# A change to a kernel

A Trainium2 kernel in raw Bass. Each change is traced through the code before it is run; then its result is given, and at the end why.

## The inputs

From the reference program:

~~~python
kernel_name = 'mk_flamingo_gated_d1_seqx_r4_a3a7af'
~~~

The reference program's inputs, by name, type and shape:

~~~text
x: float32 [16, 256, 256]
ctx_1024: float32 [16, 256, 256]
g_xattn: float32 [1]
g_ffn: float32 [1]
L0_xattn_wq: float32 [256, 256]
L0_xattn_wk: float32 [256, 256]
L0_xattn_wv: float32 [256, 256]
L0_ffn_Wg: float32 [8, 256]
L0_ffn_W1: float32 [8, 704, 256]
L0_ffn_W2: float32 [8, 704, 256]
L0_ffn_W3: float32 [8, 256, 704]
~~~

## The kernel

This version passes the check below. Parts that the changes do not touch are left out, as marked.

~~~python
from contextlib import ExitStack
import numpy as np
import concourse.bass as bass
from concourse import mybir
ALU = mybir.AluOpType
ACT = mybir.ActivationFunctionType
F32 = mybir.dt.float32
BF16 = mybir.dt.bfloat16
F16 = mybir.dt.float16
I32 = mybir.dt.int32
U32 = mybir.dt.uint32
AX_X = mybir.AxisListType.X
P = 128
EPS = 1e-5
TOP_K = 2
ONE = 1 << 23
XN_EXP = 11
def gated_cross_attention_and_experts(nc, x, ctxT, g_xattn, g_ffn, wqT, wkT, wv, WgT, W1T, W2T, W3T, out):
    B, S, D = x.shape
    E = WgT.shape[1]
    H = W3T.shape[0]
    T = B * S
    KD = D // P
    KT = S // P
    NT = T // P
    KH, KF = 6, 4
# ... lines 27 to 29 left out
    ROW = D + 16
    W_AT, ID_AT = D, D + E
    RING = 8
    REGION = T + P
    MOE_TILES = (TOP_K * T + E * (P - 1)) // P
    BANK = 512
    ARENA = 6656
    PLAN = 5120
    assert S == KT * P and D == KD * P and KT == 2 and KD == 2 and E == 8 and HB <= BANK and B % 2 == 0
    assert sum(HC) == H and KF * P <= BANK and RING % 2 == 0
# ... lines 40 to 45 stand in the diff
    out_v = out[0:T].rearrange("(b t p) d -> b p t d", p=P, t=KT)
    W1_v = W1T.rearrange("(c p) (e h) -> p c e h", p=P, e=E)
    W2_v = W2T.rearrange("(c p) (e h) -> p c e h", p=P, e=E)
    W3_v = W3T[0:KF * P].rearrange("(k p) e d -> p k e d", p=P)
    W3_w = W3T[KF * P:H].rearrange("(k p) e d -> p k e d", p=HL)
    xs = nc.dram_tensor("rows_by_expert", (E * REGION, ROW), F32, kind="Internal").ap()
    with ExitStack() as ctx:
        def sb(name, shape, dt=F32):
            return ctx.enter_context(nc.sbuf_tensor(name, shape, dt))
        def sem(name):
            return ctx.enter_context(nc.semaphore(name))
        psum = ctx.enter_context(nc.psum_tensor("psum", [P, 8, BANK], F32))
        bank = [psum[:, i, :] for i in range(8)]
        arena = ctx.enter_context(nc.sbuf_tensor("arena", [P, ARENA], F32))
        def carve(at, shape, rows=P):
# ... lines 61 to 67 left out
        w1 = [sb(f"w1_{n}", [P, KD, E * H], F16) for n in ("hi", "lo")]
        w2 = [sb(f"w2_{n}", [P, KD, E * H], F16) for n in ("hi", "lo")]
        w3 = [sb(f"w3_{n}", [P, KH, E * D], F16) for n in ("hi", "lo")]
        wg = [sb(f"wg_{n}", [P, KD, E], F16) for n in ("hi", "lo")]
        w12_in = sb("w12_in", [P, 2, KD, H])
# ... lines 73 to 79 stand in the diff
        wk_t = carve(5632, [KD, D])
        wv_s = sb("wv_s", [P, KD, D])
        wg_s = sb("wg_s", [P, KD, E])
        qk = sb("qk", [P, KD, D])
        ident = sb("ident", [P, P])
        ident16 = sb("ident16", [P, P], F16)
        ones_f = sb("ones_f", [P, P])
        before = sb("before", [P, P], BF16)
        ones = sb("ones", [P, P], BF16)
        neg_half = sb("neg_half", [P, 4])
        iota_e = sb("iota_e", [P, E])
        region_of = sb("region_of", [P, E])
        token = sb("token", [P, NT], I32)
# ... lines 93 to 96 left out
        tanh_g = sb("tanh_g", [P, 2])
        xa = sb("xa", [P, RING * KT, D])
        xn2r = sb("xn2r", [P, 2, KT, ROW])
        xn2f = carve(0, [KT, D])
        ctx_s = carve(1024, [2, KD, S])
        stats = sb("stats", [P, 2, 4, 6])
# ... lines 103 to 108 stand in the diff
        v_s = carve(4096, [2, KT, D])
# ... lines 110 to 123 stand in the diff
        place = sb("place", [P, KT, E])
        placed = sb("placed", [P, KT, TOP_K, E])
        slot_i = sb("slot_i", [P, 2, KT * TOP_K], I32)
        cnt = sb("cnt", [P, E])
        cnt_i = sb("cnt_i", [P, E], I32)
# ... lines 129 to 148 left out
        at = 2 * ROW + 2 * D
# ... lines 150 to 171 left out
        s_sq = sem("s_sq")
        s_ssq = sem("s_ssq")
        s_half = sem("s_half")
        s_scale = sem("s_scale")
        s_hi12 = sem("s_hi12")
        s_hi3 = sem("s_hi3")
        s_lo12 = sem("s_lo12")
        s_lo3 = sem("s_lo3")
        s_wg = sem("s_wg")
# ... lines 181 to 186 stand in the diff
        s_st1 = sem("s_st1")
        s_st2 = sem("s_st2")
        s_mv = sem("s_mv")
        s_ve = sem("s_ve")
        s_rstd = sem("s_rstd")
        s_xn1 = sem("s_xn1")
        s_xn2 = sem("s_xn2")
        s_t1 = sem("s_t1")
        s_t1_copied = sem("s_t1_copied")
        s_z = sem("s_z")
        s_z_copied = sem("s_z_copied")
        s_v = sem("s_v")
        s_v_copied = sem("s_v_copied")
        s_sc = sem("s_sc")
        s_max = sem("s_max")
# ... lines 202 to 208 stand in the diff
        s_t2 = sem("s_t2")
        s_t2_copied = sem("s_t2_copied")
        s_rt = sem("s_rt")
# ... lines 212 to 218 stand in the diff
        s_seen = sem("s_seen")
        s_rank = sem("s_rank")
        s_place = sem("s_place")
        s_placed = sem("s_placed")
        s_slot = sem("s_slot")
        s_scat = [sem(f"s_scat{k}") for k in range(2)]
# ... lines 225 to 250 left out
        t1_ps = bank[0].rearrange("p (c s) -> p c s", c=KD)
        z_ps = bank[1].rearrange("p (c s) -> p c s", c=KD)
        v_ps = bank[2].rearrange("p (t d) -> p t d", t=KT)
        sc_ps = bank[3].rearrange("p (t s) -> p t s", t=KT)
        pt_ps = bank[4].rearrange("p (t s) -> p t s", t=KT)
        o_ps = bank[5].rearrange("p (t d) -> p t d", t=KT)
        t2_ps = bank[6].bitcast(F16).rearrange("p (h c s) -> p h c s", h=2, c=KD)
        rt_ps = bank[7][:, 0:KT * E]
        rank_ps = bank[7][:, 64:64 + KT * E]
        cnt_ps = bank[7][:, 128:128 + E]
        ssq_ps = bank[7][:, 192:194]
# ... lines 262 to 266 left out
        def at_least(eng, s, v):
            if not (isinstance(v, int) and v <= 0):
                eng.wait_ge(s, v)
        def wait_alone(eng, s, v):
            if not (isinstance(v, int) and v <= 0):
                if not isinstance(v, int):
                    v = eng.to_reg(v)
                eng.wait_ge(s_const, CONSTS)
                eng.wait_ge(s, v)
        def x_at(i, k):
            return KT * (2 * (i % (RING // 2)) + k)
        def over_batches(eng, step):
            def peeled(n):
                step(n, n // 2, n % 2, lambda m: 0 <= m < B)
            for n in range(-2, 4):
                peeled(n)
# ... lines 283 to 299 stand in the diff
        @block.sync
        def _(sp):
            def load_x(m, i, k):
                at_least(sp, s_st1, m - 1)
                at_least(sp, s_x2st[k], 16 * (i - RING // 2 + 1))
                row = x_v[bass.ds(m, 1)].rearrange("a p t d -> (a p) t d")
                sp.dma_start(xa[:, bass.ds(x_at(i, k), KT), :], row).then_inc(s_x[k], 16)
            def load_ctx(m, k):
                at_least(sp, s_v, m - 1)
                row = ctx_v[bass.ds(m, 1)].rearrange("a p c s -> (a p) c s")
                sp.dma_start(ctx_s[:, k], row).then_inc(s_ctx[k], 16)
            def load_w12(m, e, k):
                at_least(sp, s_lo12, m - 1)
                src = (W1_v, W2_v)[k][:, :, bass.ds(e, 1), :].rearrange("p c e h -> p c (e h)")
                sp.dma_start(w12_in[:, k], src).then_inc(s_w12[k], 16)
            def load_w3(e):
                at_least(sp, s_lo3, e)
                sp.dma_start(w3_in[:, 0:KF, :], W3_v[:, :, bass.ds(e, 1), :].rearrange("p k e d -> p k (e d)")).then_inc(s_w3, 16)
                sp.dma_start(w3_in[0:HL, KF:KH, :], W3_w[:, :, bass.ds(e, 1), :].rearrange("p k e d -> p k (e d)")).then_inc(s_w3, 16)
            load_x(0, 0, 0)
            sp.dma_start(wq_t, wqT.rearrange("(c p) d -> p c d", p=P)).then_inc(s_w, 16)
            sp.dma_start(wk_t, wkT.rearrange("(c p) d -> p c d", p=P)).then_inc(s_w, 16)
            load_ctx(0, 0)
            sp.dma_start(wv_s[:], wv.rearrange("(c p) d -> p c d", p=P)).then_inc(s_w, 16)
            load_x(1, 0, 1)
            sp.dma_start(wg_s[:], WgT.rearrange("(c p) e -> p c e", p=P)).then_inc(s_w, 16)
            with nc.allow_non_contiguous_dma(reason="one gate to every partition"):
                sp.dma_start(gates[:, 0:1], g_xattn.rearrange("(a n) -> a n", a=1).to_broadcast([P, 1])).then_inc(s_gate, 16)
                sp.dma_start(gates[:, 1:2], g_ffn.rearrange("(a n) -> a n", a=1).to_broadcast([P, 1])).then_inc(s_gate, 16)
# ... lines 329 to 349 stand in the diff
                sp.dma_start(xs[bass.ds(at, P), :], zrow[:]).then_inc(s_pad, 16)
            for k in range(2):
                sp.wait_ge(s_scat[k], 16 * KT * TOP_K * (B // 2))
            sp.wait_ge(s_pad, 16 * E)
            sp.wait_ge(s_map, 1)
            def load_rows(i, k):
                at_least(sp, s_xgt, i - 1)
                at_least(sp, s_meta, i - 1)
                at = sp.value_load(row_i[0:1, bass.ds(i, 1)], min_val=0, max_val=E * REGION - P)
                sp.dma_start(xg[:, k, :], xs[bass.ds(at, P), :]).then_inc(s_xg[k], 16)
# ... lines 360 to 368 left out
            for k in range(2):
                sp.wait_ge(s_add[k], 16 * ((MOE_TILES + 1 - k) // 2))
        @block.gpsimd
        def _(pool):
            pool.memset(ident[:], 0.0).then_inc(s_pool, 1)
            pool.memset(ones[:], 1.0).then_inc(s_pool, 1)
# ... lines 375 to 390 left out
            pool.tensor_copy(ident16[:], ident[:])
            pool.iota(token[:], [[P, NT]], base=0, channel_multiplier=1)
            pool.iota(iota_e[:], [[1, E]], base=0, channel_multiplier=0, allow_small_or_imprecise_dtypes=True)
            pool.iota(region_of[:], [[REGION, E]], base=0, channel_multiplier=0, allow_small_or_imprecise_dtypes=True)
# ... lines 395 to 423 stand in the diff
            pool.wait_ge(s_dummy, 16)
            def add_rows(i, j, k):
                if k == 0:
                    if not (isinstance(i, int) and i == 0):
# ... lines 428 to 431 left out
                pool.indirect_dma_start(
                    out=out[:, :], out_offset=bass.IndirectOffsetOnAxis(ap=id_s[:, k:k + 1], axis=0),
                    in_=y_s[:, k, :], in_offset=None, compute_op=ALU.add).then_inc(s_add[k], 16)
# ... lines 435 to 442 left out
        def _(act):
            act.wait_ge(s_gate, 32)
            act.activation(tanh_g[:], gates[:], ACT.Tanh).then_inc(s_tanh, 1)
            act.wait_ge(s_qk, 1)
            act.activation(qk[:], z_ps, ACT.Copy).then_inc(s_qk_copied, 1)
            act.wait_ge(s_w, 64)
            act.activation(wg[0][:].bitcast(BF16), wg_s[:], ACT.Square,
# ... lines 450 to 461 stand in the diff
                                         accum_out=ssq[:, 0:1])
                    if k == 1:
                        wait_alone(act, s_w3, 32 * i + 32)
# ... lines 465 to 496 stand in the diff
                if on(i):
                    act.wait_ge(s_g, i + 1)
                    at_least(act, s_hmul, i)
                    act.activation(act_g, g_ps, ACT.Silu, scale=g_unscale[:, bass.ds(i, 1)]).then_inc(s_silu, 1)
                if on(i - 1):
                    act.wait_ge(s_ht, i)
                    act.activation(hid_t[0][:, 0:KF, :], ht_ps[0], ACT.Copy).then_inc(s_ht_a, 1)
                    act.activation(hid_t[0][0:HL, KF:KH, :], ht_ps[1], ACT.Copy).then_inc(s_ht_a, 1)
# ... lines 505 to 508 left out
                    act.activation(y_s[:, 1 - k, :], y_ps, ACT.Copy, scale=y_scale[:, 1 - k:2 - k]).then_inc(s_y_copied, 1)
            over_moe_tiles(act, moe_step)
        @block.tensor
        def _(pe):
# ... lines 513 to 520 left out
            pe.wait_ge(s_sq, 1)
            pe.matmul(ssq_ps[:, 0:1], ones_f[:], ssq[:, 0:1], start=True, stop=True).then_inc(s_ssq, 1)
# ... lines 523 to 527 left out
            def product(dst, left, right):
                for t in range(2):
                    for c in range(2):
                        ins = pe.matmul(dst[:, t, :], left[:, c, t * P:(t + 1) * P], right[:, c, :],
                                        start=(c == 0), stop=(c == 1))
                return ins
            def step(n, i, k, on):
                if on(n):
                    pe.wait_ge(s_ctx[k], 16 * i + 16)
                    at_least(pe, s_z_copied, n)
# ... lines 538 to 564 stand in the diff
                            for c in range(KD):
# ... lines 566 to 581 stand in the diff
                    turn(t1_ps, xn1[:, 1 - k], KT, KD).then_inc(s_t1, 1)
            over_batches(pe, step)
            pe.wait_ge(s_seen, B)
            pe.wait_ge(s_place, B)
            pe.matmul(cnt_ps, ones[:], seen[:, 0, 0, :], start=True, stop=True).then_inc(s_cnt, 1)
            pe.wait_ge(s_lo12, 2 * E)
            pe.wait_ge(s_lo3, E)
# ... lines 589 to 604 left out
            def moe_step(i, j, k, on):
                if on(i):
# ... lines 607 to 609 left out
                    to_hidden(g_ps, w1, e, k).then_inc(s_g, 1)
                if on(i - 1):
                    pe.wait_ge(s_h, i)
                    at_least(pe, s_ht_b, 2 * i - 2)
                    for c in range(KH):
                        dst = ht_ps[0][:, c, :] if c < KF else ht_ps[1][:, c - KF, :]
# ... lines 616 to 620 left out
                if on(i):
                    at_least(pe, s_hmul, i)
                    to_hidden(u_ps, w2, e, k).then_inc(s_u, 1)
                if on(i - 1):
# ... lines 625 to 627 left out
                    for q, (h_part, w_part) in enumerate(PARTS):
                        for c in range(KH):
                            ins = pe.matmul(y_ps, hid_t[h_part][0:HC[c], c, :], w3[w_part][0:HC[c], c, bass.ds(e1 * D, D)],
                                            start=(q == 0 and c == 0), stop=(q == 2 and c == KH - 1))
                    ins.then_inc(s_y, 1)
            over_moe_tiles(pe, moe_step)
        @block.vector
# ... lines 635 to 734 stand in the diff
                    dve.wait_ge(s_place, m + 1)
                    for c in range(TOP_K):
                        ins = dve.tensor_tensor(placed[:, :, c, :], hot[:, :, c, :], place[:], ALU.mult)
# ... lines 738 to 775 stand in the diff
                plan[0] += 1
                ins.then_inc(s_plan, 1)
                dve.wait_ge(s_plan, plan[0])
            dve.wait_ge(s_cnt, 1)
# ... lines 780 to 795 left out
            link(dve.tensor_tensor(tile_row, tile_row, tile_off, ALU.add))
            link(dve.tensor_scalar(is_over, iota_i[:], tile_end[:, E - 1:E], None, ALU.is_ge))
            link(dve.tensor_scalar(tile_off[0:1], tile_row[0:1], -float(P), pad_f[0:1, E - 1:E], ALU.mult, ALU.add))
            link(dve.tensor_tensor(tile_off[0:1], tile_off[0:1], is_over[0:1], ALU.mult))
# ... lines 800 to 805 stand in the diff
                                   iota_e[:].unsqueeze(1).to_broadcast([P, MOE_TILES, E]), ALU.is_equal))
            link(dve.tensor_tensor(past_n, is_past, w_unscale[:, 0, :].bitcast(F32).unsqueeze(1).to_broadcast([P, MOE_TILES, E]), ALU.mult))
            dve.tensor_reduce(g_unscale[:], past_n, AX_X, ALU.add).then_inc(s_map, 1)
            link(dve.tensor_tensor(y_unscale[:], is_past, unscale_y[:].unsqueeze(1).to_broadcast([P, MOE_TILES, E]), ALU.mult))
            def take_rows(i, k):
                dve.wait_ge(s_xgt, i + 1)
                dve.tensor_copy(xg_t[:, k], xgt_ps).then_inc(s_xgt_copied, 1)
                dve.tensor_tensor(wsel[:, k], xg[:, k, W_AT:W_AT + E],
                                  y_unscale[:, bass.ds(i, 1), :].rearrange("p a e -> p (a e)"), ALU.mult).then_inc(s_wsel, 1)
                dve.wait_ge(s_wsel, i + 1)
                dve.tensor_reduce(wsum[:, k:k + 1], wsel[:, k], AX_X, ALU.add)
            def moe_step(i, j, k, on):
                if on(i - 1):
                    for h in range(2):
                        dve.wait_ge(s_ht_a, 2 * i - 1 + h)
                        rows, cols = (P, slice(0, KF)) if h == 0 else (HL, slice(KF, KH))
                        dve.tensor_tensor(hid_t[1][0:rows, cols, :], ht_ps[h], hid_t[0][0:rows, cols, :], ALU.subtract).then_inc(s_ht_b, 1)
                if on(i + 1):
                    take_rows(i + 1, 1 - k)
                if on(i):
# ... lines 826 to 828 left out
                    dve.tensor_tensor(hid, u_ps, act_g, ALU.mult).then_inc(s_hmul, 1)
# ... lines 830 to 835 left out
                    dve.tensor_scalar(h_exp[:], h_cap[:].bitcast(I32), 255 * ONE, None, ALU.bitwise_and).then_inc(s_hexp, 1)
                    dve.wait_ge(s_hexp, i + 1)
                    dve.tensor_scalar(h_scale[:], h_exp[:], -1.0, 268.0 * ONE, ALU.mult, ALU.add)
                    dve.tensor_scalar(h_unscale[:], h_exp[:], -14.0 * ONE, None, ALU.add).then_inc(s_hscale, 1)
                    dve.wait_ge(s_hscale, i + 1)
                    dve.tensor_scalar(hid, hid, h_scale[:].bitcast(F32), None, ALU.mult).then_inc(s_h, 1)
# ... lines 842 to 875 left out
~~~

## The check

Each version is built for the chip and then run in the instruction-level simulator with its race detector on. The run must end, and the outputs must be finite and agree with the reference within bounds. A version can fail by a data race, a semaphore race, a deadlock, NaN or inf, wrong values, a read of memory that it has not written, or a refusal by the build. The simulator fills memory that was never written with NaN and refuses most reads of bytes that still belong to an earlier tile.

## Change 1, to the kernel above

~~~diff
--- before.py
+++ after.py
@@ -40,6 +40,7 @@
     assert E * 2 == B
     PARTS = [(0, 0), (1, 0), (0, 1)]
     CONSTS = 2
+    UNROLL = 4
     ch = [sum(HC[:c]) for c in range(KH)]
     x_v = x.rearrange("b (t p) d -> b p t d", p=P)
     ctx_v = ctxT.rearrange("b (c p) s -> b p c s", p=P)
@@ -73,7 +74,8 @@
         w3_in = sb("w3_in", [P, KH, D])
         ssq = sb("ssq", [P, 2])
         rt_unscale = sb("rt_unscale", [P, 1], I32)
-        half_exp = sb("half_exp", [P, 2], I32)
+        rt_half = sb("rt_half", [P, 1], I32)
+        halves = sb("halves", [P, 3, E], I32)
         w_scale = sb("w_scale", [P, 2], I32)
         w_unscale = sb("w_unscale", [P, 3, E], I32)
         wq_t = carve(5120, [KD, D])
@@ -103,6 +105,8 @@
         mv = sb("mv", [P, 2, 4, 2])
         var_eps = sb("var_eps", [P, 2, 4])
         rstd = sb("rstd", [P, 2, 4])
+        neg_mean = sb("neg_mean", [P, 2, 4])
+        shift = sb("shift", [P, 2, 4])
         xn1 = carve(2048, [2, KT, D])
         xn1_t = carve(3072, [KD, S])
         z_s = carve(3584, [KD, S])
@@ -110,14 +114,11 @@
         nmax = sb("nmax", [P, 2, KT])
         probs = carve(5120, [KT, S])
         sums = sb("sums", [P, 2, KT])
-        rsum = sb("rsum", [P, KT])
         oscale = sb("oscale", [P, KT])
         probs_t = carve(5632, [KT, S])
         xn2_t = carve(6144, [512]).bitcast(F16).rearrange("p (h c s) -> p h c s", h=2, c=KD)
-        rscore = sb("rscore", [P, KT, E])
         top8 = sb("top8", [P, KT, 8])
         idx8 = sb("idx8", [P, KT, 8], U32)
-        idx_f = sb("idx_f", [P, KT, TOP_K])
         hot = sb("hot", [P, KT, TOP_K, E])
         mask = sb("mask", [P, KT, E], BF16)
         seen = sb("seen", [P, 2, 2, E], BF16)
@@ -181,6 +182,8 @@
         s_pool = sem("s_pool")
         s_x2st = [sem(f"s_x2st{k}") for k in range(2)]
         s_xf = sem("s_xf")
+        s_xh = sem("s_xh")
+        s_pow = sem("s_pow")
         s_dummy = sem("s_dummy")
         s_x = [sem(f"s_x{k}") for k in range(2)]
         s_ctx = [sem(f"s_ctx{k}") for k in range(2)]
@@ -202,7 +205,6 @@
         s_exp = sem("s_exp")
         s_pt = sem("s_pt")
         s_pt_copied = sem("s_pt_copied")
-        s_rsum = sem("s_rsum")
         s_oscale = sem("s_oscale")
         s_pv = sem("s_pv")
         s_x2 = sem("s_x2")
@@ -212,7 +214,6 @@
         s_rcopy = sem("s_rcopy")
         s_top = sem("s_top")
         s_idx = sem("s_idx")
-        s_idxf = sem("s_idxf")
         s_hot = sem("s_hot")
         s_mask = sem("s_mask")
         s_seen1 = sem("s_seen1")
@@ -283,17 +284,19 @@
             with eng.Fori(2, B // 2 - 1) as i:
                 for k in range(2):
                     step(2 * i + k, i, k, lambda m: True)
-            for n in range(B - 2, B + 2):
+            for n in range(B - 2, B + 3):
                 peeled(n)
-        def over_moe_tiles(eng, step):
+        def over_moe_tiles(eng, step, before=lambda i, n: None):
             def peeled(i):
+                before(i, 1)
                 step(i, i // 2, i % 2, lambda m: 0 <= m < MOE_TILES)
-            first, last = 4, MOE_TILES - 2 - MOE_TILES % 2
+            first, last = 4, (MOE_TILES - 1) // UNROLL * UNROLL
             for i in range(-1, first):
                 peeled(i)
-            with eng.Fori(first // 2, last // 2) as j:
-                for k in range(2):
-                    step(2 * j + k, j, k, lambda m: True)
+            with eng.Fori(first // UNROLL, last // UNROLL) as r:
+                before(UNROLL * r, UNROLL)
+                for u in range(UNROLL):
+                    step(UNROLL * r + u, UNROLL // 2 * r + u // 2, u % 2, lambda m: True)
             for i in range(last, MOE_TILES + 1):
                 peeled(i)
         block = ctx.enter_context(nc.Block())
@@ -329,21 +332,25 @@
             load_w12(0, 0, 0)
             sp.wait_ge(s_const, CONSTS)
             sp.dma_start(out[T:T + P, :], zrow[:, 0:D]).then_inc(s_dummy, 16)
-            def step(m, i, k, x_on=True, more=True):
-                if x_on:
-                    load_x(m + 2, i + 1, k)
-                if more:
-                    load_ctx(m + 1, 1 - k)
+            load_x(2, 1, 0)
+            load_x(3, 1, 1)
+            load_ctx(1, 1)
+            def step(m, i, k, on):
+                if on(m + 4):
+                    load_x(m + 4, i + 2, k)
+                if on(m + 2):
+                    load_ctx(m + 2, k)
+                if on(m + 1):
                     load_w12(m + 1, i + k, 1 - k)
                 if k == 0:
                     load_w3(i)
             for m in range(6):
-                step(m, m // 2, m % 2)
-            with sp.Fori(3, E - 1) as i:
+                step(m, m // 2, m % 2, lambda m: True)
+            with sp.Fori(3, B // 2 - 2) as i:
                 for k in range(2):
-                    step(2 * i + k, i, k)
-            for k in range(2):
-                step(B - 2 + k, E - 1, k, False, k == 0)
+                    step(2 * i + k, i, k, lambda m: True)
+            for m in range(B - 4, B):
+                step(m, m // 2, m % 2, lambda m: m < B)
             sp.wait_ge(s_pad_at, 1)
             for e in range(E):
                 at = sp.value_load(pad_i[0:1, e:e + 1], min_val=e * REGION, max_val=e * REGION + T)
@@ -395,29 +402,34 @@
             pool.iota(iota_i[:], [[1, MOE_TILES]], base=0, channel_multiplier=0,
                       allow_small_or_imprecise_dtypes=True).then_inc(s_const, CONSTS)
             def step(n, i, k, on):
-                a, b = (0 if on(n - 1) else 2), (4 if on(n + 2) else 2)
-                if a < b:
-                    wait_alone(pool, s_mv, n + 3)
-                if on(n - 1):
-                    ins = pool.tensor_scalar(var_eps[:, k, 0:2], mv[:, k, 0:2, 1], EPS, 2.0 ** (-2 * XN_EXP), ALU.add, ALU.mult)
-                if on(n + 2):
-                    ins = pool.tensor_scalar(var_eps[:, k, 2:4], mv[:, k, 2:4, 1], EPS, None, ALU.add)
-                if a < b:
-                    ins.then_inc(s_ve, 1)
-                    pool.wait_ge(s_ve, n + 3)
-                    pool.tensor_tensor(rstd[:, k, a:b], var_eps[:, k, a:b], neg_half[:, a:b], ALU.pow).then_inc(s_rstd, 1)
-                if on(n - 1):
-                    pool.wait_ge(s_xf, n)
-                    pool.tensor_tensor(xn2r[:, 1 - k, :, D // 2:D].bitcast(F16), xn2f,
-                                       xn2r[:, 1 - k, :, 0:D // 2].bitcast(F16), ALU.subtract).then_inc(s_xn2, 1)
-                if on(n - 2):
-                    wait_alone(pool, s_slot, n - 1)
+                if on(n - 2):
+                    pool.wait_ge(s_xh, n - 1)
+                    pool.wait_ge(s_xf, n - 1)
+                    pool.tensor_tensor(xn2r[:, k, :, D // 2:D].bitcast(F16), xn2f,
+                                       xn2r[:, k, :, 0:D // 2].bitcast(F16), ALU.subtract).then_inc(s_xn2, 1)
+                if on(n - 3):
+                    wait_alone(pool, s_slot, n - 2)
                     for t in range(KT):
                         for c in range(TOP_K):
                             col = t * TOP_K + c
                             pool.indirect_dma_start(
-                                out=xs[:, :], out_offset=bass.IndirectOffsetOnAxis(ap=slot_i[:, k, col:col + 1], axis=0),
-                                in_=xn2r[:, k, t, :], in_offset=None).then_inc(s_scat[k], 16)
+                                out=xs[:, :], out_offset=bass.IndirectOffsetOnAxis(ap=slot_i[:, 1 - k, col:col + 1], axis=0),
+                                in_=xn2r[:, 1 - k, t, :], in_offset=None).then_inc(s_scat[1 - k], 16)
+                a, b = (0 if on(n - 1) else 2), (4 if on(n + 2) else 2)
+                if a < b:
+                    if on(n):
+                        pool.wait_ge(s_xn1, n + 1)
+                    wait_alone(pool, s_mv, n + 3)
+                if on(n - 1):
+                    pool.tensor_scalar(var_eps[:, k, 0:2], mv[:, k, 0:2, 1], EPS, 2.0 ** (-2 * XN_EXP), ALU.add, ALU.mult)
+                if on(n + 2):
+                    pool.tensor_scalar(var_eps[:, k, 2:4], mv[:, k, 2:4, 1], EPS, None, ALU.add)
+                if a < b:
+                    pool.tensor_scalar(neg_mean[:, k, a:b], mv[:, k, a:b, 0], -1.0, None, ALU.mult).then_inc(s_ve, 1)
+                    pool.wait_ge(s_ve, n + 3)
+                    pool.tensor_tensor(rstd[:, k, a:b], var_eps[:, k, a:b], neg_half[:, a:b], ALU.pow).then_inc(s_pow, 1)
+                    pool.wait_ge(s_pow, n + 3)
+                    pool.tensor_tensor(shift[:, k, a:b], neg_mean[:, k, a:b], rstd[:, k, a:b], ALU.mult).then_inc(s_rstd, 1)
             over_batches(pool, step)
             for k in range(2):
                 pool.wait_ge(s_x2st[k], 16 * (B // 2))
@@ -450,12 +462,57 @@
                            accum_out=ssq[:, 0:1]).then_inc(s_sq, 1)
             act.wait_ge(s_scale, 1)
             act.activation(wg[0][:], wg_s[:], ACT.Copy, scale=w_scale[:, 0:1].bitcast(F32)).then_inc(s_wg, 1)
+            def norm(dst, at, t, col):
+                return act.activation(dst, xa[:, bass.ds(at + t, 1), :].rearrange("p a d -> p (a d)"), ACT.Identity,
+                                      scale=rstd[:, col[0], col[1] + t:col[1] + t + 1], bias=shift[:, col[0], col[1] + t:col[1] + t + 1])
             def step(n, i, k, on):
+                if on(n - 2) or on(n + 1):
+                    wait_alone(act, s_rstd, n + 2)
+                if on(n - 2):
+                    if not (isinstance(n, int) and n < 3):
+                        wait_alone(act, s_xn2, n - 2)
+                    for t in range(KT):
+                        ins = norm(xn2f[:, t, :], x_at(i - 1, k), t, (1 - k, 0))
+                    ins.then_inc(s_xf, 1)
                 if on(n):
                     act.wait_ge(s_z, n + 1)
                     act.activation(z_s, z_ps, ACT.Copy).then_inc(s_z_copied, 1)
+                if on(n + 1):
+                    if not (isinstance(n, int) and n < 1):
+                        wait_alone(act, s_t1, n)
+                    for t in range(KT):
+                        ins = norm(xn1[:, 1 - k, t, :], x_at(i + k, 1 - k), t, (1 - k, 2))
+                    ins.then_inc(s_xn1, 1)
+                if on(n):
                     act.wait_ge(s_v, n + 1)
-                    act.activation(v_s[:, k], v_ps, ACT.Copy).then_inc(s_v_copied, 1)
+                    act.activation(v_s[:, k], v_ps, ACT.Copy, scale=tanh_g[:, 0:1]).then_inc(s_v_copied, 1)
+                if on(n - 1):
+                    act.wait_ge(s_pt, n)
+                    act.activation(probs_t, pt_ps, ACT.Copy).then_inc(s_pt_copied, 1)
+                    wait_alone(act, s_scale, n + 1)
+                    e = i - 1 + k
+                    act.activation((w1, w2)[1 - k][0][:, :, bass.ds(e * H, H)], w12_in[:, 1 - k], ACT.Copy,
+                                   scale=w_scale[:, 0:1].bitcast(F32)).then_inc(s_hi12, 1)
+                if on(n - 2):
+                    act.wait_ge(s_t2, n - 1)
+                    act.activation(xn2_t, t2_ps, ACT.Copy).then_inc(s_t2_copied, 1)
+                    act.wait_ge(s_x2, n - 1)
+                    at_least(act, s_x2st[k], 16 * (i - 1))
+                    act.dma_start(out_v[bass.ds(n - 2, 1)].rearrange("a p t d -> (a p) t d"),
+                                  xa[:, bass.ds(x_at(i - 1, k), KT), :]).then_inc(s_x2st[k], 16)
+                if on(n):
+                    act.wait_ge(s_max, n + 1)
+                    for t in range(KT):
+                        ins = act.activation(probs[:, t, :], sc_ps[:, t, :], ACT.Exp, bias=nmax[:, k, t:t + 1],
+                                             accum_out=sums[:, k, t:t + 1])
+                    ins.then_inc(s_exp, 1)
+                if on(n - 1) and k == 0:
+                    act.activation(w3[0][:, :, bass.ds(e * D, D)], w3_in[:], ACT.Copy,
+                                   scale=w_scale[:, 1:2].bitcast(F32)).then_inc(s_hi3, 1)
+                if on(n + 1):
+                    act.wait_ge(s_t1, n + 2)
+                    act.activation(xn1_t, t1_ps, ACT.Copy).then_inc(s_t1_copied, 1)
+                if on(n):
                     act.wait_ge(s_w12[k], 16 * i + 16)
                     wait_alone(act, s_ssq, n + 1)
                     ins = act.activation((w1, w2)[k][0][:, :, bass.ds(i * H, H)].bitcast(BF16), w12_in[:, k], ACT.Square,
@@ -465,32 +522,6 @@
                         ins = act.activation(w3[0][:, :, bass.ds(i * D, D)].bitcast(BF16), w3_in[:], ACT.Square,
                                              accum_out=ssq[:, 1:2])
                     ins.then_inc(s_sq, 1)
-                if on(n - 1):
-                    act.wait_ge(s_pt, n)
-                    act.activation(probs_t, pt_ps, ACT.Copy).then_inc(s_pt_copied, 1)
-                if on(n - 2):
-                    act.wait_ge(s_t2, n - 1)
-                    act.activation(xn2_t, t2_ps, ACT.Copy).then_inc(s_t2_copied, 1)
-                    act.wait_ge(s_x2, n - 1)
-                    at_least(act, s_x2st[k], 16 * (i - 1))
-                    act.dma_start(out_v[bass.ds(n - 2, 1)].rearrange("a p t d -> (a p) t d"),
-                                  xa[:, bass.ds(x_at(i - 1, k), KT), :]).then_inc(s_x2st[k], 16)
-                if on(n):
-                    act.wait_ge(s_max, n + 1)
-                    for t in range(KT):
-                        ins = act.activation(probs[:, t, :], sc_ps[:, t, :], ACT.Exp, bias=nmax[:, k, t:t + 1],
-                                             accum_out=sums[:, k, t:t + 1])
-                    ins.then_inc(s_exp, 1)
-                if on(n + 1):
-                    act.wait_ge(s_t1, n + 2)
-                    act.activation(xn1_t, t1_ps, ACT.Copy).then_inc(s_t1_copied, 1)
-                if on(n):
-                    wait_alone(act, s_scale, n + 2)
-                    act.activation((w1, w2)[k][0][:, :, bass.ds(i * H, H)], w12_in[:, k], ACT.Copy,
-                                   scale=w_scale[:, 0:1].bitcast(F32)).then_inc(s_hi12, 1)
-                    if k == 1:
-                        act.activation(w3[0][:, :, bass.ds(i * D, D)], w3_in[:], ACT.Copy,
-                                       scale=w_scale[:, 1:2].bitcast(F32)).then_inc(s_hi3, 1)
             over_batches(act, step)
             act.wait_ge(s_map, 2)
             def moe_step(i, j, k, on):
@@ -538,27 +569,39 @@
                     product(z_ps, qk, ctx_s[:, k]).then_inc(s_z, 1)
                     at_least(pe, s_v_copied, n)
                     product(v_ps, ctx_s[:, k], wv_s).then_inc(s_v, 1)
-                if on(n - 1):
+                if on(n - 3):
+                    pe.wait_ge(s_seen1, n - 2)
+                    pe.matmul(rank_ps, before[:], mask[:].rearrange("p t e -> p (t e)"), start=True, stop=False)
+                    pe.matmul(rank_ps, ones[:], seen[:, 1 - k].rearrange("p t e -> p (t e)"),
+                              start=False, stop=True).then_inc(s_rank, 1)
+                if on(n - 1):
+                    at_least(pe, s_rcopy, n - 2)
+                    pe.wait_ge(s_sq, n + 1)
+                    w = 2 - k
+                    pe.matmul(ssq_ps[:, 0:w], ones_f[:], ssq[:, 0:w], start=True, stop=True).then_inc(s_ssq, 1)
                     pe.wait_ge(s_exp, n)
                     at_least(pe, s_pt_copied, n - 1)
                     turn(pt_ps, probs, KT, KT).then_inc(s_pt, 1)
+                if on(n):
+                    pe.wait_ge(s_z_copied, n + 1)
+                    pe.wait_ge(s_t1_copied, n + 1)
+                    product(sc_ps, xn1_t, z_s).then_inc(s_sc, 1)
                 if on(n - 2):
                     pe.wait_ge(s_xn2, n - 1)
                     at_least(pe, s_t2_copied, n - 2)
                     for h in range(2):
                         ins = turn(t2_ps[:, h], xn2r[:, k, :, h * D // 2:(h + 1) * D // 2].bitcast(F16), KT, KD, ident16)
                     ins.then_inc(s_t2, 1)
-                if on(n):
-                    pe.wait_ge(s_z_copied, n + 1)
-                    pe.wait_ge(s_t1_copied, n + 1)
-                    product(sc_ps, xn1_t, z_s).then_inc(s_sc, 1)
-                    at_least(pe, s_place, n - 2)
-                    pe.wait_ge(s_sq, n + 2)
-                    w = 1 + k
-                    pe.matmul(ssq_ps[:, 0:w], ones_f[:], ssq[:, 0:w], start=True, stop=True).then_inc(s_ssq, 1)
+                if on(n - 1):
+                    pe.wait_ge(s_pt_copied, n)
+                    pe.wait_ge(s_v_copied, n)
+                    at_least(pe, s_x2, n - 1)
+                    product(o_ps, probs_t, v_s[:, 1 - k]).then_inc(s_pv, 1)
                 if on(n - 2):
                     pe.wait_ge(s_t2_copied, n - 1)
                     at_least(pe, s_place, n - 2)
+                    if on(n - 1):
+                        pe.wait_ge(s_scale, n + 1)
                     pe.wait_ge(s_wg, 2)
                     for t in range(KT):
                         for q, (a, b) in enumerate(PARTS):
@@ -566,16 +609,6 @@
                                 ins = pe.matmul(rt_ps[:, t * E:(t + 1) * E], xn2_t[:, a, c, t * P:(t + 1) * P], wg[b][:, c, :],
                                                 start=(q == 0 and c == 0), stop=(q == 2 and c == KD - 1))
                     ins.then_inc(s_rt, 1)
-                if on(n - 1):
-                    pe.wait_ge(s_pt_copied, n)
-                    pe.wait_ge(s_v_copied, n)
-                    at_least(pe, s_x2, n - 1)
-                    product(o_ps, probs_t, v_s[:, 1 - k]).then_inc(s_pv, 1)
-                if on(n - 2):
-                    pe.wait_ge(s_seen1, n - 1)
-                    pe.matmul(rank_ps, before[:], mask[:].rearrange("p t e -> p (t e)"), start=True, stop=False)
-                    pe.matmul(rank_ps, ones[:], seen[:, k].rearrange("p t e -> p (t e)"),
-                              start=False, stop=True).then_inc(s_rank, 1)
                 if on(n + 1):
                     pe.wait_ge(s_xn1, n + 2)
                     at_least(pe, s_t1_copied, n + 1)
@@ -635,100 +668,37 @@
         def _(dve):
             dve.wait_ge(s_const, CONSTS)
             dve.wait_ge(s_tanh, 1)
-            def scales(w, n):
-                dve.tensor_scalar(half_exp[:, 0:w], ssq_ps[:, 0:w].bitcast(I32), 24, None,
+            def scales(half_exp, w, n):
+                dve.tensor_scalar(half_exp, ssq_ps[:, 0:w].bitcast(I32), 24, None,
                                   ALU.logical_shift_right).then_inc(s_half, 1)
                 dve.wait_ge(s_half, n + 2)
-                dve.tensor_scalar(w_scale[:, 0:w], half_exp[:, 0:w], -float(ONE), 203.0 * ONE, ALU.mult,
+                dve.tensor_scalar(w_scale[:, 0:w], half_exp, -float(ONE), 203.0 * ONE, ALU.mult,
                                   ALU.add).then_inc(s_scale, 1)
-            def unscale(dst, col, less):
-                return dve.tensor_scalar(dst, half_exp[:, col:col + 1], float(ONE), float((51 - less) * ONE), ALU.mult, ALU.add)
+            def unscale(dst, half_exp, less):
+                return dve.tensor_scalar(dst, half_exp, float(ONE), float((51 - less) * ONE), ALU.mult, ALU.add)
             dve.wait_ge(s_ssq, 1)
-            scales(1, -1)
-            unscale(rt_unscale[:], 0, XN_EXP)
+            scales(rt_half[:], 1, -1)
+            unscale(rt_unscale[:], rt_half[:], XN_EXP)
             dve.wait_ge(s_scale, 1)
             dve.wait_ge(s_wg, 1)
             dve.scalar_tensor_tensor(out=wg[1][:], in0=wg_s[:], scalar=w_scale[:, 0:1].bitcast(F32), in1=wg[0][:],
                                      op0=ALU.mult, op1=ALU.subtract).then_inc(s_wg, 1)
+            def tile(at, t):
+                return xa[:, bass.ds(at + t, 1), :].rearrange("p a d -> p (a d)")
             def step(n, i, k, on):
-                if on(n + 2):
-                    m = n + 2
-                    at = x_at(i + 1, k)
-                    wait_alone(dve, s_x[k], 16 * (i + 1) + 16)
-                    for t in range(KT):
-                        ins = dve.bn_stats(stats[:, k, 2 + t, :], xa[:, bass.ds(at + t, 1), :].rearrange("p a d -> p (a d)"))
-                    ins.then_inc(s_st1, 1)
-                    wait_alone(dve, s_st1, m + 1)
-                    for t in range(KT):
-                        ins = dve.bn_aggr(mv[:, k, 2 + t, :], stats[:, k, 2 + t, :])
-                    if not on(n - 1):
-                        ins.then_inc(s_mv, 1)
-                if on(n - 1):
-                    dve.wait_ge(s_exp, n)
-                    dve.reciprocal(rsum[:], sums[:, 1 - k, :]).then_inc(s_rsum, 1)
-                    dve.wait_ge(s_rsum, n)
-                    dve.tensor_scalar(oscale[:], rsum[:], tanh_g[:, 0:1], None, ALU.mult).then_inc(s_oscale, 1)
-                if on(n):
-                    dve.wait_ge(s_sc, n + 1)
-                    dve.tensor_reduce(nmax[:, k, :], sc_ps, AX_X, ALU.max, negate=True).then_inc(s_max, 1)
-                    dve.wait_ge(s_ssq, n + 2)
-                    if on(n - 2):
-                        dve.wait_ge(s_rt, n - 1)
-                    at_least(dve, s_hi12, n)
-                    scales(1 + k, n)
-                    unscale(w_unscale[:, k, bass.ds(i, 1)], 0, XN_EXP)
-                    if k == 1:
-                        unscale(w_unscale[:, 2, bass.ds(i, 1)], 1, 0)
-                if on(n - 2):
-                    m = n - 2
-                    dve.wait_ge(s_rt, m + 1)
-                    dve.tensor_scalar(rscore[:].rearrange("p t e -> p (t e)"), rt_ps, rt_unscale[:].bitcast(F32), None,
-                                      ALU.mult).then_inc(s_rcopy, 1)
-                    wait_alone(dve, s_rcopy, m + 1)
-                    for t in range(KT):
-                        ins = dve.max(top8[:, t, :], rscore[:, t, :])
-                    ins.then_inc(s_top, 1)
-                    wait_alone(dve, s_top, m + 1)
-                    for t in range(KT):
-                        ins = dve.max_index(idx8[:, t, :], top8[:, t, :], rscore[:, t, :])
-                    ins.then_inc(s_idx, 1)
-                    dve.tensor_copy(xn2r[:, k, :, ID_AT].bitcast(I32), token[:, bass.ds(KT * m, KT)])
-                    dve.wait_ge(s_idx, m + 1)
-                    dve.tensor_copy(idx_f[:], idx8[:, :, 0:TOP_K]).then_inc(s_idxf, 1)
-                    dve.wait_ge(s_idxf, m + 1)
-                    dve.tensor_tensor(hot[:].rearrange("p t c e -> p (t c) e"),
-                                      idx_f[:].rearrange("p t c -> p (t c)").unsqueeze(2).to_broadcast([P, KT * TOP_K, E]),
-                                      iota_e[:].unsqueeze(1).to_broadcast([P, KT * TOP_K, E]), ALU.is_equal).then_inc(s_hot, 1)
-                    dve.wait_ge(s_hot, m + 1)
-                    at_least(dve, s_rank, m)
-                    dve.tensor_tensor(mask[:], hot[:, :, 0, :], hot[:, :, 1, :], ALU.add).then_inc(s_mask, 1)
-                    dve.wait_ge(s_mask, m + 1)
-                    at_least(dve, s_seen, m)
-                    dve.tensor_tensor(xn2r[:, k, :, W_AT:W_AT + E], mask[:], rscore[:], ALU.mult)
-                    dve.tensor_tensor(seen[:, k, 1, :], seen[:, k, 0, :], mask[:, 0, :], ALU.add).then_inc(s_seen1, 1)
-                    dve.wait_ge(s_seen1, m + 1)
-                    dve.tensor_tensor(seen[:, 1 - k, 0, :], seen[:, k, 1, :], mask[:, 1, :], ALU.add).then_inc(s_seen, 1)
-                if on(n - 1):
-                    m = n - 1
-                    at = x_at(*((i - 1, 1) if k == 0 else (i, 0)))
-                    dve.wait_ge(s_oscale, m + 1)
-                    dve.wait_ge(s_pv, m + 1)
-                    for t in range(KT):
-                        row = xa[:, bass.ds(at + t, 1), :].rearrange("p a d -> p (a d)")
-                        ins = dve.scalar_tensor_tensor(out=row, in0=o_ps[:, t, :], scalar=oscale[:, t:t + 1], in1=row,
-                                                       op0=ALU.mult, op1=ALU.add)
-                    ins.then_inc(s_x2, 1)
-                    wait_alone(dve, s_x2, m + 1)
-                    for t in range(KT):
-                        row = xa[:, bass.ds(at + t, 1), :].rearrange("p a d -> p (a d)")
-                        ins = dve.bn_stats(stats[:, k, t, :], row)
-                    ins.then_inc(s_st2, 1)
-                    wait_alone(dve, s_st2, m + 1)
-                    for t in range(KT):
-                        ins = dve.bn_aggr(mv[:, k, t, :], stats[:, k, t, :])
-                    ins.then_inc(s_mv, 1)
-                if on(n - 2):
-                    m = n - 2
+                if on(n - 2) or on(n + 1):
+                    dve.wait_ge(s_rstd, n + 2)
+                if on(n - 2):
+                    m, at = n - 2, x_at(i - 1, k)
+                    at_least(dve, s_scat[k], 16 * KT * TOP_K * (i - 1))
+                    for t in range(KT):
+                        ins = dve.tensor_scalar(xn2r[:, k, t, 0:D // 2].bitcast(F16), tile(at, t), mv[:, 1 - k, t, 0:1],
+                                                rstd[:, 1 - k, t:t + 1], ALU.subtract, ALU.mult)
+                    ins.then_inc(s_xh, 1)
+                if on(n - 1):
+                    dve.wait_ge(s_ssq, n + 1)
+                if on(n - 3):
+                    m = n - 3
                     dve.wait_ge(s_rank, m + 1)
                     dve.tensor_tensor(place[:], rank_ps.rearrange("p (t e) -> p t e", t=KT),
                                       region_of[:].unsqueeze(1).to_broadcast([P, KT, E]), ALU.add).then_inc(s_place, 1)
@@ -738,38 +708,89 @@
                     ins.then_inc(s_placed, 1)
                     dve.wait_ge(s_placed, m + 1)
                     with nc.allow_low_precision(reason="whole numbers below 2 ** 24"):
-                        dve.tensor_reduce(slot_i[:, k, :], placed[:].rearrange("p t c e -> p (t c) e"), AX_X,
+                        dve.tensor_reduce(slot_i[:, 1 - k, :], placed[:].rearrange("p t c e -> p (t c) e"), AX_X,
                                           ALU.add).then_inc(s_slot, 1)
-                if on(n - 1) or on(n + 2):
-                    dve.wait_ge(s_rstd, n + 3)
-                if on(n - 1):
-                    m = n - 1
-                    if not (isinstance(m, int) and m < 2):
-                        dve.wait_ge(s_scat[1 - k], 16 * KT * TOP_K * (i - 1 + k))
-                    at_least(dve, s_xn2, m)
-                    for t in range(KT):
-                        row = xa[:, bass.ds(at + t, 1), :].rearrange("p a d -> p (a d)")
-                        for dst in (xn2f[:, t, :], xn2r[:, 1 - k, t, 0:D // 2].bitcast(F16)):
-                            ins = dve.tensor_scalar(dst, row, mv[:, k, t, 0:1], rstd[:, k, t:t + 1], ALU.subtract, ALU.mult)
-                    ins.then_inc(s_xf, 1)
+                if on(n - 1):
+                    e = i - 1 + k
+                    half_exp = halves[:, 1 - k:3 - 2 * k, bass.ds(e, 1)].rearrange("p m a -> p (m a)")
+                    scales(half_exp, 2 - k, n - 1)
                 if on(n + 2):
                     m = n + 2
                     at = x_at(i + 1, k)
-                    at_least(dve, s_t1, m - 1)
-                    for t in range(KT):
-                        row = xa[:, bass.ds(at + t, 1), :].rearrange("p a d -> p (a d)")
-                        ins = dve.tensor_scalar(xn1[:, k, t, :], row, mv[:, k, 2 + t, 0:1], rstd[:, k, 2 + t:3 + t],
-                                                ALU.subtract, ALU.mult)
-                    ins.then_inc(s_xn1, 1)
+                    wait_alone(dve, s_x[k], 16 * (i + 1) + 16)
+                    for t in range(KT):
+                        ins = dve.bn_stats(stats[:, k, 2 + t, :], tile(at, t))
+                    ins.then_inc(s_st1, 1)
+                    wait_alone(dve, s_st1, m + 1)
+                    for t in range(KT):
+                        ins = dve.bn_aggr(mv[:, k, 2 + t, :], stats[:, k, 2 + t, :])
+                    if not on(n - 1):
+                        ins.then_inc(s_mv, 1)
+                if on(n - 1):
+                    dve.wait_ge(s_exp, n)
+                    dve.reciprocal(oscale[:], sums[:, 1 - k, :]).then_inc(s_oscale, 1)
                 if on(n):
-                    dve.wait_ge(s_hi12, n + 1)
-                    w = (w1, w2)[k]
-                    dve.scalar_tensor_tensor(out=w[1][:, :, bass.ds(i * H, H)], in0=w12_in[:, k], scalar=w_scale[:, 0:1].bitcast(F32),
-                                             in1=w[0][:, :, bass.ds(i * H, H)], op0=ALU.mult, op1=ALU.subtract).then_inc(s_lo12, 1)
-                    if k == 1:
-                        dve.wait_ge(s_hi3, i + 1)
-                        dve.scalar_tensor_tensor(out=w3[1][:, :, bass.ds(i * D, D)], in0=w3_in[:], scalar=w_scale[:, 1:2].bitcast(F32),
-                                                 in1=w3[0][:, :, bass.ds(i * D, D)], op0=ALU.mult, op1=ALU.subtract).then_inc(s_lo3, 1)
+                    dve.wait_ge(s_sc, n + 1)
+                    dve.tensor_reduce(nmax[:, k, :], sc_ps, AX_X, ALU.max, negate=True).then_inc(s_max, 1)
+                if on(n - 1):
+                    m, at = n - 1, x_at(i - 1 + k, 1 - k)
+                    dve.wait_ge(s_oscale, m + 1)
+                    dve.wait_ge(s_pv, m + 1)
+                    for t in range(KT):
+                        ins = dve.scalar_tensor_tensor(out=tile(at, t), in0=o_ps[:, t, :], scalar=oscale[:, t:t + 1], in1=tile(at, t),
+                                                       op0=ALU.mult, op1=ALU.add)
+                    ins.then_inc(s_x2, 1)
+                if on(n - 2):
+                    r = n - 2
+                    wait_alone(dve, s_rt, r + 1)
+                    for t in range(KT):
+                        ins = dve.max(top8[:, t, :], rt_ps[:, t * E:(t + 1) * E])
+                    ins.then_inc(s_top, 1)
+                if on(n - 1):
+                    wait_alone(dve, s_x2, m + 1)
+                    for t in range(KT):
+                        ins = dve.bn_stats(stats[:, k, t, :], tile(at, t))
+                    ins.then_inc(s_st2, 1)
+                if on(n - 2):
+                    wait_alone(dve, s_top, r + 1)
+                    for t in range(KT):
+                        ins = dve.max_index(idx8[:, t, :], top8[:, t, :], rt_ps[:, t * E:(t + 1) * E])
+                    ins.then_inc(s_idx, 1)
+                if on(n - 1):
+                    wait_alone(dve, s_st2, m + 1)
+                    for t in range(KT):
+                        ins = dve.bn_aggr(mv[:, k, t, :], stats[:, k, t, :])
+                    ins.then_inc(s_mv, 1)
+                if on(n - 2):
+                    dve.tensor_copy(xn2r[:, k, :, ID_AT].bitcast(I32), token[:, bass.ds(KT * r, KT)])
+                    dve.wait_ge(s_idx, r + 1)
+                    dve.tensor_tensor(hot[:], idx8[:, :, 0:TOP_K].unsqueeze(3).to_broadcast([P, KT, TOP_K, E]),
+                                      iota_e[:].unsqueeze(1).unsqueeze(1).to_broadcast([P, KT, TOP_K, E]),
+                                      ALU.is_equal).then_inc(s_hot, 1)
+                if on(n - 1):
+                    dve.wait_ge(s_hi12, n)
+                    w = (w1, w2)[1 - k]
+                    dve.scalar_tensor_tensor(out=w[1][:, 0:1, bass.ds(e * H, H)], in0=w12_in[:, 1 - k, 0:1], scalar=w_scale[:, 0:1].bitcast(F32),
+                                             in1=w[0][:, 0:1, bass.ds(e * H, H)], op0=ALU.mult, op1=ALU.subtract)
+                if on(n - 2):
+                    dve.wait_ge(s_hot, r + 1)
+                    at_least(dve, s_rank, r)
+                    dve.tensor_tensor(mask[:], hot[:, :, 0, :], hot[:, :, 1, :], ALU.add).then_inc(s_mask, 1)
+                if on(n - 1):
+                    dve.scalar_tensor_tensor(out=w[1][:, 1:2, bass.ds(e * H, H)], in0=w12_in[:, 1 - k, 1:2], scalar=w_scale[:, 0:1].bitcast(F32),
+                                             in1=w[0][:, 1:2, bass.ds(e * H, H)], op0=ALU.mult, op1=ALU.subtract).then_inc(s_lo12, 1)
+                if on(n - 2):
+                    dve.wait_ge(s_mask, r + 1)
+                    at_least(dve, s_seen, r)
+                    dve.tensor_tensor(seen[:, k, 1, :], seen[:, k, 0, :], mask[:, 0, :], ALU.add).then_inc(s_seen1, 1)
+                    dve.scalar_tensor_tensor(out=xn2r[:, k, :, W_AT:W_AT + E], in0=rt_ps.rearrange("p (t e) -> p t e", t=KT),
+                                             scalar=rt_unscale[:].bitcast(F32), in1=mask[:], op0=ALU.mult, op1=ALU.mult).then_inc(s_rcopy, 1)
+                    dve.wait_ge(s_seen1, r + 1)
+                    dve.tensor_tensor(seen[:, 1 - k, 0, :], seen[:, k, 1, :], mask[:, 1, :], ALU.add).then_inc(s_seen, 1)
+                if on(n - 1) and k == 0:
+                    dve.wait_ge(s_hi3, i)
+                    dve.scalar_tensor_tensor(out=w3[1][:, :, bass.ds(e * D, D)], in0=w3_in[:], scalar=w_scale[:, 1:2].bitcast(F32),
+                                             in1=w3[0][:, :, bass.ds(e * D, D)], op0=ALU.mult, op1=ALU.subtract).then_inc(s_lo3, 1)
             over_batches(dve, step)
             plan = [0]
             def link(ins):
@@ -800,6 +821,8 @@
             link(dve.tensor_copy(e_i[:], tile_e[0:1]))
             dve.scalar_tensor_tensor(out=row_i[:], in0=tile_row[0:1], scalar=float(P), in1=tile_off[0:1],
                                      op0=ALU.mult, op1=ALU.add).then_inc(s_map, 1)
+            unscale(w_unscale[:, 0:2, :], halves[:, 0:2, :], XN_EXP)
+            link(unscale(w_unscale[:, 2, :], halves[:, 2, :], 0))
             link(dve.tensor_tensor(unscale_y[:], w_unscale[:, 1, :].bitcast(F32), w_unscale[:, 2, :].bitcast(F32), ALU.mult))
             link(dve.tensor_scalar(unscale_y[:], unscale_y[:], tanh_g[:, 1:2], None, ALU.mult))
             link(dve.tensor_tensor(is_past, tile_e.unsqueeze(2).to_broadcast([P, MOE_TILES, E]),
~~~

### Trace

1. Hunks in order.
- `UNROLL = 4`.
- `half_exp` becomes `rt_half` and `halves` [P,3,E]; `neg_mean`, `shift` added; `rsum`, `rscore`, `idx_f` removed.
- Semaphores: `s_xh`, `s_pow` added; `s_rsum`, `s_idxf` removed.
- `over_batches` peels to B+2; `over_moe_tiles` unrolls by 4.
- SP: x prefetched at m+4, ctx at m+2.
- Pool: subtract moves to batch n-2, scatter to n-3; `neg_mean`, `shift` computed.
- ACT: `norm` writes `xn2f`, `xn1`; weight hi copies one step later; `tanh_g` scales `v_s`.
- PE: rank at n-3, ssq at n-1; bank 7 waits changed.
- DVE: step reordered; `max` reads `rt_ps`; `unscale` moved after the loop.

2. Constants. B=16, T=4096, MOE_TILES=(8192+1016)//128=71. `last`=70//4*4=68, `Fori(1,17)` covers 4..67, peeled 68..71; j=2r+u//2 equals i//2. SP: m=0..5, `Fori(3,6)` gives 6..11, then 12..15; `load_x` reaches batch 15 at m=11. The batch loop covers n=4..13, where n-3 to n+2 are all valid. Callers in left-out lines are not traced.

3. SP order, a deadlock? `load_x(2)` waits `s_st1`>=1, made in DVE step -2 from x(0). `load_ctx(m+2)` waits `s_v`>=m+1 (PE step m). `load_w12(m+1)` waits `s_lo12`>=m, made in DVE step m from `s_hi12`>=m (ACT step m). `load_x(m+4)` waits `s_st1`>=m+3 (DVE step m) and the store of batch m-4 (`s_x2st`>=16*(i-1), ACT step m-2). `load_w3(i)` at m=2i waits `s_lo3`>=i, DVE step 2i; ACT needs it in step 2i+1. Each wait refers to a step whose loads are already issued.

4. Counts. `s_mv`, `s_ve`, `s_pow`, `s_rstd` rise once per step n=-2..16, value n+3; ACT and DVE wait `s_rstd`>=n+2, the previous pool step. `s_sq` is n+2 after ACT step n; PE step n waits n+1. `s_ssq` is n+1 after PE step n; ACT step n waits n+1 before overwriting `ssq`. `scales(…, n-1)` waits `s_half`>=n+1 and brings `s_scale` to n+1, which ACT and PE wait for. All agree.

5. A cross-engine cycle in step n? ACT: `s_rstd` n+2, `s_xn2` n-2 (pool n-1), `s_z`, `s_t1` n (PE n-1), `s_pt` n. PE: `s_rcopy` n-2 (DVE n-1), `s_xn2` n-1 from the head of pool n, which needs `s_xh` and `s_xf` from the heads of DVE n and ACT n. DVE head waits `s_scat[k]`>=64*(i-1): batch n-4, scattered in pool step n-1 before its `rstd`. Pool n waits `s_slot` n-2 (early DVE n, after rank in early PE n). DVE `s_max` precedes ACT's Exp; `s_pv` needs `s_pt_copied`; `s_rt` needs `s_t2_copied`, whose `act.wait_ge(s_x2, n - 1)` afterwards refers to DVE n-1. No cycle forms.

6. Bank 7 holds rt, rank and ssq. PE rank in step n waits `s_seen1`>=n-2, but in DVE step n-1 the order is now `seen1` increment, then `scalar_tensor_tensor(... in0=rt_ps ...).then_inc(s_rcopy)`. Is that read of `rt_ps` ordered before rank's write? Before rank, PE waits on `s_ctx`, `s_z_copied`>=n, `s_v_copied`>=n, `s_seen1`. The copies come from early ACT step n-1, before DVE's tail. `at_least(pe, s_rcopy, n - 2)` stands after the two rank matmuls, in the `on(n - 1)` block. First case n=3: DVE step 2 raises `s_seen1` to 1, then reads `rt_ps` (columns 0..15); PE step 3 passes `s_seen1`>=1 and writes `rank_ps` (columns 64..79) on the same 128 partitions. The last part of PE step 2 waits `s_xn1`>=4, and z, v of step 3 need ctx and the copies of ACT step 2. Nothing orders the pair. The Trainium skill, "PSUM — Partial Sum Buffer", states that two engines on one bank and quadrant collide even at disjoint columns. In the passing code the only `rt_ps` read (into `rscore`) preceded `s_seen1` through the `s_rcopy` wait. This is a bank conflict.

7. Second pair in bank 7. DVE step n waits `s_ssq`>=n+1 before `place` reads `rank_ps`, so the ssq write is finished; `scales` follows. PE's rt matmuls wait `s_place`>=n-2 and `s_scale`>=n+1, covering both reads. The ssq write follows `s_rcopy`. Rt is read after `s_rt`. These close. At n=17, 18 no ssq write exists.

8. `stats[:, k, 2+t]` and `mv[:, k]`. DVE step n overwrites `mv[:, k]`, last read by pool step n-2 (`neg_mean`), covered by `s_rstd`>=n+2, and by DVE step n-1's `xh`, same engine with several waits between. `rstd[:, k]`, `shift[:, k]` written in pool n were read by ACT step n-1: `s_xn1`>=n+1 marks the xn1 norm of that step, issued after its xn2f norm. DVE's read is covered by `s_mv`>=n+3. At n=16 `on(n)` is false, but `s_xf`>=15 (ACT step 16) follows ACT step 15 and closes it.

9. `xa` overwrite. ACT's xn1 norm of batch m (step m-1) precedes DVE's residual in step m+1 through `s_pv`, which depends on `s_t1`. The xn2f norm of batch n-2 reads residual rows written before `s_mv`, hence before `s_rstd`. The slot reload waits for the store, which ACT issues later in that step; ACT's norm read and DVE's `xh` read are both covered through `s_t2`, waited just before the store.

10. `xn2r[:, k]`. The ID and weight columns are written after DVE's `s_scat[k]` wait. Pool's lower half follows `s_xh`. The scatter waits `s_slot`, which a later DVE instruction raises in the next DVE step, behind the write of the weight columns. `slot_i[:, 1-k]` of batch n-3 last served batch n-5, whose scatter DVE step n-1 waited for.

11. `w_scale`. DVE step n overwrites it; ACT's hi copies of step n-1 are covered by `s_hi12`>=n-1 and `s_hi3`. The w3 copy at k=0 follows the `s_scale` wait earlier in the step. ACT's Square into `w[0]` slice precedes the hi copy through `s_sq`, `s_ssq`, `s_scale`. `halves[:, 1-k:3-2k]`: k=1 gives slot 0 (w1), k=0 gives slots 1..2 (w2, w3), matching w=2-k. All 24 entries are written before `unscale`.

12. `oscale` and `sums`: reciprocal waits `s_exp`; the previous read is before `s_x2`, which DVE waits on itself. `probs` rewrite waits `s_max`, and ACT already waited `s_pt`>=n. Values: tanh moved into `v_s` is equivalent; top-k on unscaled scores keeps order, the scale being a positive power of two. New operands: one PSUM input each, fp32 scale and bias pointers on ACT, no PSUM on pool. New tensors add under 200 bytes per partition.

13. Counts, indices and values hold and no cycle appears. The fault is step 6: the rank matmul into bank 7 is unordered against DVE's `rt_ps` read, first at n=3, on every batch afterwards. The run should stop with a data race of the PSUM bank kind.

Verdict before the run: it fails with a data race (chance of passing: 22 in 100).

### Result

The version failed with a data race.

~~~text
PsumBankConflict: PSUM bank conflict (core 0): PE WRITE(psum) and the earlier DVE READ(psum) both use PSUM bank 7, partitions 0-31, and nothing orders them: the earlier instruction is DVE instruction #60 and engine PE is only synchronized with DVE instructions through #59.
Prior Instruction I-4083 : DVE TensorScalarPtr out=[dt.float32@xn2r_set+256:[[1088, 128], [272, 2], [1, 8]]] in=[dt.float32@psum_set+3584:[[4096, 128], [1, 16]], dt.float32@rt_unscale_set:[[1, 128], [1, 1]], dt.bfloat16@mask_set:[[16, 128], [1, 16]]] op0=AluOpType.mult reverse0=False op1=AluOpType.mult reverse1=False apply_transpose=False is_tensor_scalar_addr=False is_scalar_tensor_tensor=True is_tensor_tensor_scan=False negate_second_output=False  update:S[s_rcopy]++1
Current Instruction I-1542 :  PE Matmult wait:S[s_seen1]>=1 out=[dt.float32@psum_set+3648:[[4096, 128], [1, 16]]] in=[dt.bfloat16@mask_set:[[16, 128], [1, 16]], dt.bfloat16@before_set:[[128, 128], [1, 128]]] start_tensor_calc=True stop_tensor_calc=False tile_size=(128, 128) tile_position=(0, 0) 
~~~

## Trying a fix

Step 6 of the trace found it. The DVE read updating `s_rcopy` is prior instruction #60; the PE write waits only for `s_seen1>=1`, hence "through #59". The rank matmuls must wait for `s_rcopy` at `n - 2` too, before writing bank 7; the later wait comes too late.

~~~diff
--- before.py
+++ after.py
@@ -572,4 +572,5 @@
                 if on(n - 3):
                     pe.wait_ge(s_seen1, n - 2)
+                    pe.wait_ge(s_rcopy, n - 2)
                     pe.matmul(rank_ps, before[:], mask[:].rearrange("p t e -> p (t e)"), start=True, stop=False)
                     pe.matmul(rank_ps, ones[:], seen[:, 1 - k].rearrange("p t e -> p (t e)"),
~~~

Batch n-3 raises `s_rcopy` to n-2 in DVE step n-1, which needs nothing from PE step n, so the new wait closes the pair without a cycle. No space or count changes. The remaining risk is a second fault in the large reordering or in left-out callers of the unrolled expert loop. Chance of passing: 76 in 100.

The patched version passed the check.

The run confirms that the added wait closes the bank 7 pair; the patched version was not run on a chip. The patch cures the fault. It gives up only the overlap of the rank matmuls with DVE's weight-column instruction. `at_least(pe, s_rcopy, n - 2)` stays behind as a redundant wait: the new one covers it for n=3..16, and it was void for n<=2.

## Why change 1 failed

The rule comes from the Trainium skill, "PSUM — Partial Sum Buffer": two engines that access one bank and quadrant at the same time collide, also at disjoint columns. In the passing kernel the single `rt_ps` read, into `rscore`, was waited on through `s_rcopy` before the chain leading to `s_seen1`.

A chip is exposed too: when the two overlap, that page gives `PSUM_COLLISION` and mostly wrong data for the reader, here the routing weights in `xn2r` (not run).

The trace in hindsight. Step 6 decided it. Step 5 is false in one place, "`s_t1` n (PE n-1)": `s_t1` is n+2 after PE step n, so the wait for n is met in PE step n-2; this adds no cycle. Step 2 left callers in left-out lines untraced.

To carry over. When a change moves a PSUM read after the increment that another engine waits on, or moves a matmul ahead of a wait, list every region of that bank and check that each matmul into it is ordered, by a wait of its own or through a chain of waits, against every access that another engine makes to the same bank and quadrant, whatever the columns.
